# A change to a kernel

A Trainium2 kernel in Tile. Each change is traced through the code before it is run; then its result is given, and at the end why.

## The inputs

From the reference program:

~~~python
kernel_name = 'mk_flamingo_gated_d2_seqx_r4_040c79'
~~~

The reference program's inputs, by name, type and shape:

~~~text
x: float32 [2, 1024, 256]
ctx_768: float32 [2, 154, 192]
g_xattn: float32 [2]
g_ffn: float32 [2]
L0_xattn_Wq: float32 [256, 1024]
L0_xattn_Wk: float32 [192, 1024]
L0_xattn_Wv: float32 [192, 1024]
L0_xattn_Wo: float32 [1024, 256]
L0_xattn_bo: float32 [256]
L0_ffn_W1: float32 [8, 256, 1024]
L0_ffn_b1: float32 [8, 1024]
L0_ffn_W2: float32 [8, 512, 256]
L0_ffn_b2: float32 [8, 256]
L0_ffn_Wr: float32 [256, 8]
L0_ffn_br: float32 [8]
L1_xattn_Wq: float32 [256, 1024]
L1_xattn_Wk: float32 [192, 1024]
L1_xattn_Wv: float32 [192, 1024]
L1_xattn_Wout: float32 [1024, 256]
L1_xattn_bout: float32 [256]
L1_ffn_cn_w1: float32 [256, 256]
L1_ffn_cn_b1: float32 [256]
L1_ffn_cn_w2: float32 [256, 128]
L1_ffn_cn_b2: float32 [128]
L1_ffn_cn_w3: float32 [128, 64]
L1_ffn_cn_b3: float32 [64]
L1_ffn_cn_w4: float32 [64, 1]
L1_ffn_cn_b4: float32 [1]
L1_ffn_gc_w1: float32 [256, 128]
L1_ffn_gc_b1: float32 [128]
L1_ffn_gc_w2: float32 [128, 64]
L1_ffn_gc_b2: float32 [64]
L1_ffn_gc_w3: float32 [64, 1]
L1_ffn_gc_b3: float32 [1]
L1_ffn_adaptive_range: float32 [1]
~~~

## The kernel

This version passes the check below. Parts that the changes do not touch are left out, as marked.

~~~python
import math
from contextlib import ExitStack
import numpy as np
import concourse.bacc as _bacc
import concourse.bass as bass
import concourse.tile as _tile
from concourse import mybir
from concourse._compat import with_exitstack
from concourse.bass_utils import run_bass_kernel_spmd
F32 = mybir.dt.float32
F16 = mybir.dt.float16
I32 = mybir.dt.int32
# ... lines 13 to 15 left out
AX = mybir.AxisListType
PSUM = bass.MemoryType.PSUM
DRAM = bass.MemoryType.DRAM
P = 128
D = 256
NTOK = 2048
NT = NTOK // P
NB = 2
KEYS = 308
UNITS = 8
UPAD = 320
NCH = UNITS * UPAD // P
EPS = 1e-5
NE = 8
# ... lines 30 to 35 stand in the diff
SP = 4096.0
SU = 64.0
class Ordered:
    def __init__(self, tc, engine):
        self.tc, self.engine = tc, engine
# ... lines 41 to 47 left out
class Engines:
    def __init__(self, tc):
        nc = tc.nc
        self.vector = Ordered(tc, nc.vector)
        self.scalar = Ordered(tc, nc.scalar)
        self.gpsimd = Ordered(tc, nc.gpsimd)
        self.tensor = Ordered(tc, nc.tensor)
        self.sync = nc.sync
class Plan:
    def __init__(self):
        self.slots, self.now, self.count = {}, -6, 0
    def at(self, slot, rank, f, *a):
        assert slot >= self.now
        self.slots.setdefault(slot, []).append((rank, self.count, f, a))
        self.count += 1
    def run(self):
        while self.slots:
            todo = self.slots.get(self.now, [])
            while todo:
                todo.sort(key=lambda e: e[:2])
                rank, _, f, a = todo.pop(0)
                f(*a)
            self.slots.pop(self.now, None)
            self.now += 1
# ... lines 72 to 80 stand in the diff
            if act:
                nc.scalar.activation(hi, src, AF.Copy, scale=scale)
            else:
                nc.vector.tensor_scalar_mul(hi, src, scale)
        def low():
            nc.vector.scalar_tensor_tensor(lo, src, scale, hi, ALU.mult, ALU.subtract)
        return high, low
    def split(self, *a, **k):
        for f in self.split_steps(*a, **k):
            f()
    def mm3(self, ps, a, b, first=True, last=True):
        mm = self.nc.tensor.matmul
        mm(ps, a[0], b[0], start=first, stop=False)
        mm(ps, a[0], b[1], start=False, stop=False)
        mm(ps, a[1], b[0], start=False, stop=last)
    def consts(self):
        nc, tc, ins = self.nc, self.tc, self.ins
        cp = self.cp
        g = cp.tile([P, 4], F32, name="gates")
        nc.sync.dma_start(g[:, 0:2], ins["g_xattn"].broadcast_to([P, 2]))
        nc.sync.dma_start(g[:, 2:4], ins["g_ffn"].broadcast_to([P, 2]))
        self.tg = cp.tile([P, 4], F32, name="tgates")
# ... lines 103 to 109 stand in the diff
        rs = pool.tile([P, 1], F32, name=f"{tag}_rs", bufs=bufs)
        xn = pool.tile([P, D], F32, name=f"{tag}_xn", bufs=bufs)
        def moments():
            nc.vector.bn_stats(st, xt)
            nc.vector.bn_aggr(mv, st)
            nc.gpsimd.tensor_scalar(rs, mv[:, 1:2], EPS, 1.0 / (SX * SX), ALU.add, ALU.mult)
            nc.gpsimd.tensor_tensor(rs, rs, self.nhalf, ALU.pow)
        def scale():
            nc.vector.tensor_scalar(xn, xt, mv[:, 0:1], rs, ALU.subtract, ALU.mult)
# ... lines 119 to 125 stand in the diff
        cT = self.ins["ctxT"]
        a = wpool.tile([P, KEYS], F32, name="ctx_a")
        b = wpool.tile([P, KEYS], F32, name="ctx_b")
        nc.sync.dma_start(a, cT[0:P])
        nc.sync.dma_start(b[0:64], cT[P:192])
        nc.sync.dma_start(b[64:128], cT[P:192])
        self.c1 = [pool.tile([P, KEYS], F16, name=f"c1_{i}") for i in range(2)]
        self.c2 = [pool.tile([P, KEYS], F16, name=f"c2_{i}") for i in range(2)]
        def convert():
            self.split(self.c1[0], self.c1[1], a, SX)
            self.split(self.c2[0], self.c2[1], b, SX)
        return convert
    def ctx_weight(self, pool, w, pair, tag, bufs):
        nc = self.nc
        s = slice(pair * D, (pair + 1) * D)
        a = pool.tile([P, D], F32, name="cw_a", bufs=2)
        b = pool.tile([P, D], F32, name="cw_b", bufs=2)
        nc.sync.dma_start(a, w[0:P, s])
        nc.sync.dma_start(b[0:64], w[P:192, s])
        nc.sync.dma_start(b[64:128], w[P:192, s])
        hi, lo, st = (pool.tile([P, D], F16, name=f"{tag}_{n}", bufs=bufs) for n in ("hi", "lo", "st"))
        def convert():
            nc.scalar.activation(hi, a, AF.Copy, scale=SW)
            nc.scalar.activation(st, b, AF.Copy, scale=SW)
            nc.vector.scalar_tensor_tensor(lo, a, SW, hi, ALU.mult, ALU.subtract)
            nc.vector.scalar_tensor_tensor(st[64:128], b[64:128], SW, st[64:128], ALU.mult, ALU.subtract)
        return (hi, lo, st), convert
    def ctx_project(self, o, w, i, k):
        mm = self.nc.tensor.matmul
        hi, lo, st = w
# ... lines 156 to 161 left out
    def pair_jobs(self, dst, w, alloc, batch=None):
        sc = SX / (SX * SW)
        n = KEYS // 2
        ps = {}
        def at_unit(i):
            if isinstance(dst[1], int):
                return [t[:, 2 * dst[1] + i, :KEYS] for t in dst[0]]
            return [t[:, i, :KEYS] for t in dst]
        def project(i):
            ps[i] = alloc()
            self.ctx_project(ps[i][:, :KEYS], w(), i, slice(0, KEYS))
        def place(i):
            self.split(*at_unit(i), ps[i][:, :KEYS], sc)
        def project_b():
            ps[0] = alloc().rearrange("p (i k) -> p i k", i=2)
            for i in range(2):
                self.ctx_project(ps[0][:, i, :n], w(), i, slice(batch * n, (batch + 1) * n))
        def place_b():
            for h in range(2):
                r, k = slice(h * 64, h * 64 + 64), slice(h * n, h * n + n)
                self.split(*(t[r, :, k] for t in dst), ps[0][r, :, :n], sc)
# ... lines 183 to 188 stand in the diff
        nc.sync.dma_start(
            wo, self.ins[f"L{layer}_Wo"][pair * D : (pair + 1) * D].rearrange("(u p) d -> p u d", p=P)
        )
        wos = [wpool.tile([P, 2, D], F16, name=f"{name}_{i}", bufs=bufs) for i in range(2)]
        return wos, lambda: self.split(wos[0], wos[1], wo, SW)
    def u_jobs(self, layer, U, VT, wos, pair, alloc):
        nc = self.nc
        tg = self.tgu[:, layer : layer + 1]
        c0 = pair * 5
        jobs = []
# ... lines 199 to 218 left out
    def wq_pair(self, layer, ws, pair, wpool):
        nc = self.nc
        s = slice(pair * D, (pair + 1) * D)
        w = wpool.tile([P, 2, D], F32, name="wqo", bufs=2)
        nc.sync.dma_start(w, self.ins[f"L{layer}_Wq"][:, s].rearrange("(k p) d -> p k d", p=P))
        return lambda: self.split(ws[0][:, :, s], ws[1][:, :, s], w, SW)
    def open_arena(self, pool):
        self.W1 = [pool.tile([P, NE, 2, 2 * HID], F16, name=f"arena{k}") for k in range(2)]
        a, b = (t.rearrange("p e i h -> p (e i h)") for t in self.W1)
        n = [0, 0]
        def view(f, i, shape):
            size = math.prod(shape)
            v = f[:, n[i] : n[i] + size]
            n[i] += size
            names = "abcd"[: len(shape)]
            return v.rearrange(f"p ({' '.join(names)}) -> p {' '.join(names)}", **dict(zip(names, shape)))
        self.q = [[view(a, 0, (UNITS, 2 * P)) for _ in range(2)] for _ in range(2)]
        self.xT = [view(a, 0, (4, 2 * P)) for _ in range(2)]
# ... lines 237 to 242 stand in the diff
        G = 2 if layer == 0 else 1
        keys = KEYS // G
        c = (0.125 if layer == 0 else 1.5 * 128**-0.5) / (SX * SX)
        pool, xp, psp, pss, pso = pools
        nblk = 2
        xs, Es, sms, pos, pss_t, pss_q = {}, {}, {}, {}, {}, {}
        at = plan.at
# ... lines 250 to 263 stand in the diff
                nc.gpsimd.tensor_tensor(xt, xt, bo, ALU.add)
            return (*steps[:3], turn)
        def project(blk, u0, n):
            xT, q = self.xT[blk % 2], self.q[blk % 2]
            ps = psp.tile([P, 512], F32, name="ps_q")
# ... lines 269 to 301 left out
        def exponent(t, g):
# ... lines 303 to 307 left out
            for j in range(2):
                for h in range(G):
                    i = (2 * g + j) * G + h
                    nc.scalar.activation(
# ... lines 312 to 314 left out
                        bias=nm[:, i : i + 1],
                        scale=c,
                        accum_out=sm[:, i : i + 1],
                    )
        def normalize(t, h):
            nm, sm, rc = sms[t]
            hs = slice(4 * h * G, (4 * h + 4) * G)
            nc.vector.reciprocal(rc[:, hs], sm[:, hs])
            nc.vector.tensor_scalar_mul(rc[:, hs], rc[:, hs], SP)
# ... lines 324 to 334 stand in the diff
            nc.sync.dma_start(
                self.PT[i].rearrange("p i c k -> p (i c) k"),
                self.Pb[i].rearrange("p i u k -> p (i u k)"),
                transpose=True,
            )
        def weighted(t, g):
            b = t // (NT // NB) if nb == 2 else 0
            if g == 0:
                pos[t] = pso.tile([P, 512], F32, name="ps_o")
# ... lines 344 to 373 left out
        steps = {}
        for t in range(NT):
# ... lines 376 to 388 left out
            if t % nblk == 0 and t + nblk < NT:
                for u in range(UNITS):
                    n = s + u + 1 if t else u // 2 + 4
                    at(n, 3, start_q, t // nblk + 1, u, n)
            if t >= 6:
                b = 4 * (t - 5) - 1 + layer
                at(b, 7, begin, t, b)
            if t >= 7:
                at(4 * (t - 6) - 1, 6, load_x, t)
        at(-1, 7, begin, 4, -1)
        at(1, 7, begin, 5, 1)
        for up in range(UNITS // 2):
            at(up - 1, 3.2, first_q, up)
            at(up - 1, 3.4, first_q_out, up)
        def prepare_pair(t):
            steps = [prepare(i) for i in (t, t + 1)]
            for f in zip(*steps):
                for g in f:
                    g()
        at(-5, 0, prepare_pair, 0)
        at(-1, 6, prepare_pair, 2)
    def gated_bias(self, name, gate, pool):
        nc = self.nc
        b = pool.tile([P, D], F32, name=f"gb_{name}")
# ... lines 413 to 419 stand in the diff
            pool = lambda n, b=1, s=es, **k: s.enter_context(tc.tile_pool(name=n, bufs=b, **k))
            psp = pool("a0_psq", 2, space=PSUM)
            pss = pool("a0_pss", 2, space=PSUM)
            pso = pool("a0_pso", 2, space=PSUM)
            kb = ExitStack()
            k0 = pool("a0_kb0", s=kb, side="right")
            k1 = pool("a0_kb1")
            xp = pool("a0_x", 2)
            wk = pool("a0_work")
            stage = [ExitStack()]
            wp = pool("a0_w", s=stage[0])
            new_q = lambda: psp.tile([P, 512], F32, name="ps_q")
            new_o = lambda: pso.tile([P, 512], F32, name="ps_o")
# ... lines 433 to 465 left out
            def v_job(p, b, alloc):
                return self.pair_jobs(VT[p % 2], lambda: W["v", p][0], alloc, b)[0]
            def u_jobs(p, b, alloc):
                return self.u_jobs(0, U[b], VT[p % 2], lambda: W["o", p][0], p, alloc)
            def vu_jobs(b, alloc):
                u = [u_jobs(p, b, alloc) for p in range(QTR)]
                v = [v_job(p, b, alloc) for p in range(QTR)]
                return [v[0], v[1], *u[0], v[2], *u[1], v[3], *u[2], *u[3]]
            self.consts()
            load_k(0)
            bo = self.gated_bias("L0_bo", 0, k1)
            load_x(2)
            load_x(3)
            load_k(1)
            at(-4, 0, ctx_convert)
            at(-3, 0, convert_k, 0)
            for p in range(QTR):
                product, keep = k_job(p, 0, new_q)
                at(p - 2 if p else -3, 3.3, product)
# ... lines 485 to 504 left out
            early = 10 + len(late)
            def clear():
                for t in KT[1]:
                    nc.gpsimd.memset(t, 0.0)
            at(9, 9, clear)
            for t in range(4, 7):
                at(-2, 9, load_x, t)
# ... lines 512 to 585 stand in the diff
            pool = lambda n, b=1, s=es, **k: s.enter_context(tc.tile_pool(name=n, bufs=b, **k))
            psp = pool("a1_psq", 2, space=PSUM)
            pss = pool("a1_pss", 2, space=PSUM)
            pso = pool("a1_pso", 2, space=PSUM)
# ... lines 590 to 596 stand in the diff
                nc.sync.dma_start(x1, x1d[t * P : (t + 1) * P, :])
                xin[t] = [x1]
                for k in range(2):
                    y = xp.tile([P, D], F32, name=f"yg{k}", bufs=7)
# ... lines 601 to 605 left out
            def get_x(t):
                x, *ys = xin.pop(t)
                for k, y in enumerate(ys):
                    xn = x3[:, t, :] if k else xp.tile([P, D], F32, name="xc")
                    nc.vector.scalar_tensor_tensor(xn, y, self.gate[:, k, t : t + 1], x, ALU.mult, ALU.add)
                    x = xn
                return x
            def put_x(t, ps, xb):
                nc.vector.scalar_tensor_tensor(x3[:, t, :], ps, 1.0 / (SP * SU), xb, ALU.mult, ALU.add)
# ... lines 615 to 624 stand in the diff
        nc.sync.dma_start(self.iota, self.ins["c_iota"])
        self.tok = cp.tile([P, NT], F32, name="tok")
        nc.sync.dma_start(self.tok, self.ins["c_tok"])
        self.tri = cp.tile([P, P], F16, name="tri")
        nc.sync.dma_start(self.tri, self.ins["c_tri"])
        self.tri8 = cp.tile([P, NE, NE], F32, name="tri8")
        nc.sync.dma_start(self.tri8, self.ins["c_tri8"])
        self.ones = cp.tile([P, P], F16, name="ones")
# ... lines 633 to 639 left out
        self.logits = cp.tile([P, NT, NE], F32, name="logits")
        self.top = cp.tile([P, NT, NE], F32, name="top")
        self.topi = cp.tile([P, NT, NE], U32, name="topi")
    def side_ps(self, t, pso):
        return self.side if t + 3 < NT else pso.tile([P, 512], F32, name="ps_o")[:, D:]
    def route_tile(self, t, pool, pso, xt, xsd):
        nc = self.nc
        hl = pool.tile([P, 2 * D], F16, name="rhl")
        xT = pool.tile([P, 4, P], F16, name="rxT")
        steps = self.layernorm(pool, xt, hl, "rl", 2)
# ... lines 650 to 663 left out
                        n += 1
        def largest():
            ps = ps_l[0]
            lg = self.logits[:, t, :]
# ... lines 668 to 674 stand in the diff
        HT = NT // NB
        ts = slice(b * HT, (b + 1) * HT)
        if b == 0:
            self.oh = cp.tile([P, 2, NT, NE], F32, name="r_oh")
            self.M = cp.tile([P, NT, NE], F16, name="r_M")
            self.rank = cp.tile([P, 2, NT], F32, name="r_rank")
# ... lines 681 to 746 stand in the diff
        V.tensor_tensor(cum, tiles.unsqueeze(1).broadcast_to([P, NE, NE]), self.tri8, ALU.mult)
        end = st("r_end", [P, NE])
        V.tensor_reduce(end, cum, AX.X, ALU.add)
        beg = st("r_beg", [P, NE])
        V.tensor_tensor(beg, end, tiles, ALU.subtract)
        sel = st("r_selb", [P, 2 * NT, NE])
# ... lines 753 to 759 left out
        V.tensor_reduce(tile, sel, AX.X, ALU.add)
        V.tensor_tensor(tile, tile, self.rhi.rearrange("p k t -> p (k t)"), ALU.add)
        col = st("r_col", [P, 2 * NT, MT], F16)
        V.tensor_tensor(
            col,
            self.iota[:, :MT].unsqueeze(1).broadcast_to([P, 2 * NT, MT]),
# ... lines 766 to 778 stand in the diff
            end.unsqueeze(1).broadcast_to([P, MT, NE]),
# ... lines 780 to 785 stand in the diff
        self.expert = cp.tile([P, MT], I32, name="expert")
        V.tensor_copy(self.expert, ef)
        slot = st("r_slot", [P, 2 * NT])
        V.scalar_tensor_tensor(slot, tile, float(P), self.rlo.rearrange("p k t -> p (k t)"), ALU.mult, ALU.add)
        self.slot = cp.tile([P, 2 * NT], I32, name="slot")
        V.tensor_copy(self.slot, slot)
        d = st("r_d", [P, NT])
        V.tensor_tensor(d, self.top[:, :, 1], self.top[:, :, 0], ALU.subtract)
        nc.scalar.activation(d, d, AF.Exp)
        s1 = st("r_s1", [P, NT])
        V.tensor_scalar_add(s1, d, 1.0)
        V.reciprocal(s1, s1)
        self.gate = cp.tile([P, 2, NT], F32, name="gate")
# ... lines 799 to 805 stand in the diff
        why = "the expert index is clamped to 0..7 when it is made"
        def row(w, e, *rest):
            return w[(slice(None), bass.ds(e, 1), *rest)].rearrange("p o f -> p (o f)")
        live = {}
        def fetch(j):
            xg = pool.tile([P, 2 * D], F16, name="xg", bufs=3)
# ... lines 812 to 827 stand in the diff
            nc.sync.dma_start(L["xT"], L["xg"], transpose=True)
        def hidden(j):
# ... lines 830 to 836 stand in the diff
            )
            xT = L["xT"]
            for half in range(2):
                ps = L[half] = psh.tile([P, HID], F32, name=f"ps_h{half}")
                s = slice(half * HID, (half + 1) * HID)
                for k in range(2):
                    self.mm3(
                        ps,
                        [xT[:, k, :], xT[:, 2 + k, :]],
                        [row(W1[k], e, i, s) for i in range(2)],
                        first=k == 0,
                        last=k == 1,
# ... lines 849 to 860 stand in the diff
            hl = L["hl"] = pool.tile([P, 2, HID], F16, name="m_hl", bufs=2)
            nc.scalar.activation(hl[:, 0], L["g"], AF.Copy, scale=SX / (SX * SW))
        def low(j):
            L = live[j]
            hl = L["hl"]
            nc.vector.scalar_tensor_tensor(hl[:, 1], L["g"], SX / (SX * SW), hl[:, 0], ALU.mult, ALU.subtract)
            L["aT"] = pool.tile([P, 8, P], F16, name="m_aT", bufs=2)
            nc.sync.dma_start(L["aT"], hl.rearrange("p i h -> p (i h)"), transpose=True)
        def output(j):
            L = live[j]
# ... lines 871 to 879 left out
        def store(j):
            L = live.pop(j)
            y = pool.tile([P, D], F32, name="m_y", bufs=3)
            nc.vector.scalar_tensor_tensor(y, L["b"][:, 2 * HID :], SX * SW, L["y"][:, :D], ALU.mult, ALU.add)
            nc.sync.dma_start(ysd[j * P : (j + 1) * P, :], y)
        steps = (
# ... lines 886 to 889 left out
            (low, -2),
            (store, -4),
            (hidden, 0),
            (output, -3),
        )
        for j in range(-3, MT + 4):
# ... lines 896 to 903 stand in the diff
        self.cn["w1"] = [pool.tile([P, 2, 256], F16, name=f"cn_w1_{i}") for i in range(2)]
        self.split(*self.cn["w1"], w, SW)
        for n, kt, m in (("w2", 2, 128), ("w3", 1, 64)):
# ... lines 907 to 925 left out
        for d, n, src in ((self.cn, "b4", "cn_b4"), (self.gc, "b3", "gc_b3")):
# ... lines 927 to 966 left out
        st = pool.tile([P, 6], F32, name="f_st", bufs=4)
        mv = pool.tile([P, 2], F32, name="f_mv", bufs=4)
        rs = pool.tile([P, 1], F32, name="f_rs", bufs=4)
        xn = pool.tile([P, D], F32, name="f_xn")
# ... lines 971 to 998 left out
        V = nc.vector
# ... lines 1000 to 1053 left out
        A = {}
# ... lines 1055 to 1078 left out
        live = {}
# ... lines 1080 to 1092 left out
def kernel_body(ctx, tc, ins, out):
    k = Kern(ctx, tc, ins, out)
    k.cp = ctx.enter_context(tc.tile_pool(name="const", bufs=1))
    dp = ctx.enter_context(tc.tile_pool(name="dram", bufs=1, space=DRAM))
# ... lines 1097 to 1138 stand in the diff
    p = np.arange(P)
    return {
        "c_iota": np.tile(p.astype(np.float32), (P, 1)),
        "c_ident": np.eye(P, dtype=np.float32),
# ... lines 1143 to 1147 left out
def kernel(x, ctx_768, g_xattn, g_ffn, **w):
    f = lambda a: np.ascontiguousarray(np.asarray(a))
    col = lambda a: f(a).reshape(-1, 1)
    row = lambda a: f(a).reshape(1, -1)
# ... lines 1152 to 1164 left out
    for layer in range(2):
# ... lines 1166 to 1175 left out
    ins = {
        n: nc.dram_tensor(f"in_{n}_dram", v.shape, mybir.dt.from_np(v.dtype), kind="ExternalInput").ap()
        for n, v in arrays.items()
    }
# ... lines 1180 to 1185 left out
~~~

## The check

Each version is built for the chip and then run in the instruction-level simulator with its race detector on. The run must end, and the outputs must be finite and agree with the reference within bounds. A version can fail by a data race, a semaphore race, a deadlock, NaN or inf, wrong values, a read of memory that it has not written, or a refusal by the build. The simulator fills memory that was never written with NaN and refuses most reads of bytes that still belong to an earlier tile. Tile gives a tile its slot at its first write; tiles of one tag take their slots in the order in which the code first writes them, while other ready work may be reordered; a deadlock over slots is found when the kernel is built.

## Change 1, to the kernel above

~~~diff
--- before.py
+++ after.py
@@ -30,6 +30,21 @@
 HID = 512
 MT = 2 * NTOK // P + NE - 1
 FGAP = 3
+FC = 12
+POOL2, RAW2 = 2, 6
+POOLROWS = 4
+RH = 58
+TD = 14
+LAST = (0, 1, 2, 3, 5, 6)
+ZS = 3
+KS, KN, VS, VN = -6, 4, -4, 9
+RAWB = 4
+W1S = 71
+WLEAD, WLEAD1 = 3, 1
+WPLAN = [(0, 7, 41, 1, 0)]
+WPLAN += [(0, e, 57 + 2 * i, 1, 0) for i, e in enumerate((0, 1, 4, 5))]
+WPLAN += [(0, 6, 64, 1, 0), (0, 2, 65, 1, 0), (0, 3, 66, 1, 0)]
+WPLAN += [(1, e, W1S + i, 1, 0) for i, e in enumerate((7, 0, 1, 2, 3, 4, 5, 6))]
 QTR = UNITS // 2
 SX = 16.0
 SW = 64.0
@@ -72,9 +87,7 @@
 class Kern:
     def __init__(self, ctx, tc, ins, out):
         self.ctx, self.tc, self.ins, self.out = ctx, tc, ins, out
-        self.nc = self.pinned = Engines(tc)
-    def free_order(self, on):
-        self.nc = self.tc.nc if on else self.pinned
+        self.nc = Engines(tc)
     def split_steps(self, hi, lo, src, scale, act=True):
         nc = self.nc
         def high():
@@ -103,7 +116,7 @@
         nc.scalar.activation(self.tg, g, AF.Tanh)
         self.tgu = cp.tile([P, 2], F32, name="tgu")
         nc.vector.tensor_scalar_mul(self.tgu, self.tg[:, 0:2], SU / (SX * SW))
-    def layernorm(self, pool, xt, hl, tag="ln", bufs=3):
+    def layernorm(self, pool, xt, hl, tag="ln", bufs=3, quick=False):
         nc = self.nc
         st = pool.tile([P, 6], F32, name=f"{tag}_st", bufs=bufs)
         mv = pool.tile([P, 2], F32, name=f"{tag}_mv", bufs=bufs)
@@ -119,7 +132,8 @@
         def high():
             nc.scalar.copy(hl[:, 0:D], xn)
         def low():
-            nc.gpsimd.tensor_tensor(hl[:, D : 2 * D], xn, hl[:, 0:D], ALU.subtract)
+            e = nc.vector if quick else nc.gpsimd
+            e.tensor_tensor(hl[:, D : 2 * D], xn, hl[:, 0:D], ALU.subtract)
         return moments, scale, high, low
     def load_ctx(self, wpool):
         nc, pool = self.nc, self.cp
@@ -183,6 +197,31 @@
         if batch is not None:
             return [(project_b, place_b)]
         return [(lambda: project(0), lambda: place(0)), (lambda: project(1), lambda: place(1))]
+    def context_weights(self, pool):
+        nc = self.nc
+        raw = {n: [pool.tile([P, 1024], F32, name=f"raw_{n}{i}") for i in range(2)] for n in "kv"}
+        raw["o"] = pool.tile([P, UNITS, D], F32, name="raw_o")
+        raw["q"] = pool.tile([P, 2, 1024], F32, name="raw_q")
+        loads = [(raw["o"][:, u : u + 2], self.ins["L1_Wo"][u * P : (u + 2) * P].rearrange("(u p) d -> p u d", p=P)) for u in range(0, UNITS, 2)]
+        loads += [(raw["q"][:, k], self.ins["L1_Wq"][k * P : (k + 1) * P]) for k in range(2)]
+        for n in "kv":
+            w = self.ins[f"L1_W{n}"]
+            loads += [(raw[n][0], w[0:P]), (raw[n][1][0:64], w[P:192]), (raw[n][1][64:128], w[P:192])]
+        def load():
+            if loads:
+                nc.scalar.dma_start(*loads.pop())
+        def convert(pair):
+            s = slice(pair * D, (pair + 1) * D)
+            for n in "kv":
+                hi, lo, st = (t[:, s] for t in self.cw[n])
+                a, b = (t[:, s] for t in raw[n])
+                self.split(hi, lo, a, SW)
+                nc.scalar.activation(st, b, AF.Copy, scale=SW)
+                nc.vector.scalar_tensor_tensor(st[64:128], b[64:128], SW, st[64:128], ALU.mult, ALU.subtract)
+            u = slice(2 * pair, 2 * pair + 2)
+            self.split(self.wo1[0][:, u], self.wo1[1][:, u], raw["o"][:, u], SW)
+            self.split(*(t[:, :, s] for t in self.wq0), raw["q"][:, :, s], SW)
+        return load, convert
     def wo_pair(self, layer, pair, wpool, name, bufs):
         nc = self.nc
         wo = wpool.tile([P, 2, D], F32, name="wqo", bufs=2)
@@ -237,6 +276,9 @@
         self.wq0 = [view(a, 0, (2, 1024)) for _ in range(2)]
         self.Pb = [view(b, 1, (2, UNITS // 2, UPAD)) for _ in range(3)]
         self.PT = [view(b, 1, (2, NCH // 2, P)) for _ in range(3)]
+        n[1] = 0
+        self.cw = {n_: [view(b, 1, (1024,)) for _ in range(3)] for n_ in "kv"}
+        self.wo1 = [view(b, 1, (UNITS, D)) for _ in range(2)]
     def attention(self, layer, KT, U, wq, bo, get_x, put_x, pools, plan, load_x):
         nc = self.nc
         nb = len(KT)
@@ -250,14 +292,14 @@
         if not layer:
             self.nhalf = self.cp.tile([P, 1], F32, name="nhalf")
             nc.gpsimd.memset(self.nhalf, -0.5)
-        for Pt in self.Pb:
-            nc.gpsimd.memset(Pt.rearrange("p i u k -> p (i u) k")[:, :, KEYS:], 0.0)
+        for i, Pt in enumerate(self.Pb):
+            at(ZS + 2 * i if layer else -6, 0, nc.gpsimd.memset, Pt.rearrange("p i u k -> p (i u) k")[:, :, KEYS:], 0.0)
         def prepare(t):
             blk, i = divmod(t, nblk)
             xT = self.xT[blk % 2]
             xt = xs[t] = get_x(t)
             hl = xp.tile([P, 2 * D], F16, name="xhl")
-            steps = self.layernorm(xp, xt, hl)
+            steps = self.layernorm(xp, xt, hl, quick=t < 4)
             def turn():
                 steps[3]()
                 nc.sync.dma_start(xT[:, :, i * P : (i + 1) * P], hl, transpose=True)
@@ -324,11 +366,11 @@
             Ev = Es[t, h].rearrange("p u (g k) -> p (u g) k", g=G)
             nc.gpsimd.tensor_tensor(Ev, Ev, rc[:, hs].unsqueeze(2).broadcast_to([P, 4 * G, keys]), ALU.mult)
         def high(t, h):
-            f = nc.vector.tensor_copy if h and layer == 0 else nc.scalar.copy
+            f = nc.vector.tensor_copy if h and layer == 0 and t < TD else nc.scalar.copy
             f(self.Pb[(2 * t + h) % 3][:, 0, :, :KEYS], Es[t, h])
         def low(t, h):
             Pt = self.Pb[(2 * t + h) % 3]
-            e = nc.gpsimd if h and layer == 0 else nc.vector
+            e = nc.gpsimd if h and layer == 0 and t < TD else nc.vector
             e.tensor_tensor(Pt[:, 1, :, :KEYS], Es.pop((t, h)), Pt[:, 0, :, :KEYS], ALU.subtract)
         def turn_p(t, h):
             i = (2 * t + h) % 3
@@ -413,7 +455,7 @@
         nc.sync.dma_start(b, self.ins[name].broadcast_to([P, D]))
         nc.vector.tensor_scalar_mul(b, b, self.tg[:, gate : gate + 1])
         return b
-    def layer0_attention(self, x_in, x_out, xsd, wd, KT1, U1, right):
+    def layer0_attention(self, x_in, x_out, xsd, bias, right, rows):
         nc, tc = self.nc, self.tc
         plan = Plan()
         with ExitStack() as es:
@@ -512,74 +554,34 @@
             def next_stage():
                 stage[0].close()
                 stage[0] = ExitStack()
-                stage[1:] = [pool("a0_stage", s=stage[0])]
+                stage[1:] = [pool("a0_stage", RAWB, s=stage[0])]
             at(early, 9, next_stage)
-            def weight_steps(src, dst, high, low):
+            def weight_steps(k, e, high, low, on_pool):
                 T = {}
-                def load():
-                    T["w"] = stage[1].tile(list(src.shape), F32, name="raw", bufs=2)
-                    nc.scalar.dma_start(T["w"], src)
-                    T["h"] = stage[1].tile([P, 2, *src.shape[1:]], F16, name="halves", bufs=3)
-                def store():
-                    nc.scalar.dma_start(dst, T["h"])
-                at(max(high - 2, early), 9.5, load)
-                at(high, 4, lambda: self.split_steps(T["h"][:, 0], T["h"][:, 1], T["w"], SW)[0]())
-                at(low, 4, lambda: self.split_steps(T["h"][:, 0], T["h"][:, 1], T["w"], SW)[1]())
-                at(low + 1, 3, store)
-            slot = -(-early // 4) * 4
-            for i in range(3 * NE):
-                k, e = divmod(i, NE)
-                if i < 2 * NE:
-                    src = self.ins["L0_W1"][e, k * P : (k + 1) * P, :]
-                else:
-                    src = self.ins["L0_W2"][e].rearrange("(k p) d -> p k d", p=P)
-                dst = wd[k, :, e]
-                if k == 2:
-                    dst = dst.rearrange("p i (k d) -> p i k d", d=D)
-                weight_steps(src, dst, slot + 1 + i % 2, slot + 3 + i % 2)
-                slot += 4 * (i % 2)
+                def fetch():
+                    T["hi"], T["lo"] = self.expert_matrix(k, e, self.W1[k], stage[1], on_pool)
+                at(high - (WLEAD if k != 1 else WLEAD1), 9.5, fetch)
+                at(high, 4.1, lambda: T["hi"]())
+                at(low, 4.1, lambda: T["lo"]())
+            for k, e, slot, lag, on_pool in WPLAN:
+                weight_steps(k, e, slot, slot + lag, on_pool)
             def swap():
                 kb.close()
-                p = pool("k1", s=right, side="right")
-                KT1[:] = [p.tile([P, UNITS, KEYS], F16, name=f"KT1_{i}") for i in range(2)]
-                U1[:] = [p.tile([P, NCH, D], F16, name=f"U1_{i}") for i in range(2)]
+                bias[:] = [pool("bias", s=right, side="right").tile([P, NE, 2 * HID + D], F32, name="bias")]
+                self.row = pool("row", s=rows, side="right").tile([P, 2, NT, P], F16, name="row")
+            def load_bias(e):
+                nc.sync.dma_start(bias[0][:, e], self.ins["L0_b"][e : e + 1].broadcast_to([P, 2 * HID + D]))
+            for e in range(NE):
+                at(40 + 2 * e, 9.8, load_bias, e)
             at(4 * (NT // NB - 1) + 8 + 3, 9, swap)
-            VT1 = []
-            def load_1(p):
-                if p == 0:
-                    stage.append(pool("a0_stage1", s=stage[0]))
-                    VT1[:] = [stage[2].tile([P, 2, UPAD], F16, name=f"VT1_{i}") for i in range(2)]
-                    for t in VT1:
-                        nc.gpsimd.memset(t[:, :, KEYS:], 0.0)
-                wp = stage[2]
-                W["k", p] = self.ctx_weight(wp, self.ins["L1_Wk"], p, "k", 1)
-                W["v", p] = self.ctx_weight(wp, self.ins["L1_Wv"], p, "v", 1)
-                W["o", p] = self.wo_pair(1, p, wp, "wo", 1)
-            def convert_1(p):
-                W["k", p][1]()
-                W["v", p][1]()
-                W["o", p][1]()
-            pending = [lambda: None]
-            for p in range(QTR):
-                s = 59 + 4 * p
-                at(s, 9, load_1, p)
-                at(s + 2, 4.5, convert_1, p)
-                jobs = self.pair_jobs([KT1, p], lambda p=p: W["k", p][0], new_q)
-                jobs += self.pair_jobs([VT1, 0], lambda p=p: W["v", p][0], new_q)
-                jobs += self.u_jobs(1, U1, VT1, lambda p=p: W["o", p][0], p, new_q)
-                for i, (product, keep) in enumerate(jobs):
-                    n = s + 3 + i // 2
-                    at(n, 3.6 + 0.02 * i, product)
-                    at(n, 3.61 + 0.02 * i, pending[-1])
-                    pending.append(keep)
-            at(n + 1, 3.6, pending[-1])
-            at(58, 3.6, self.route_half, 0, xp, new_q)
+            for i, f in enumerate(self.route_half(0, xp, new_q)):
+                at(RH + i, (3.9, 3.6, 3.9)[i], f)
+            for i in range(NT):
+                at(RH + 3 + i, 5.5, lambda i=i: self.route_row(i % 2, i // 2, nc.gpsimd))
             self.attention(0, KT, U, self.wq0, bo, xin.pop, put_x, (wk, xp, psp, pss, pso), plan, load_x)
-            for e in range(NE):
-                at(65 + e, 9, lambda e=e: nc.sync.dma_start(self.W1[0][:, e], wd[0, :, e]))
             plan.run()
             stage[0].close()
-    def layer1_attention(self, x1d, ysd, KT, U, wq, x3, o, sums):
+    def layer1_attention(self, x1d, ysd, x3, o, sums, cpool):
         nc, tc = self.nc, self.tc
         plan = Plan()
         with ExitStack() as es:
@@ -590,7 +592,40 @@
             kp = pool("a1_k")
             xp = pool("a1_x", 2)
             wk = pool("a1_work")
-            bo = self.gated_bias("L1_bo", 1, kp)
+            KT = [kp.tile([P, UNITS, KEYS], F16, name=f"KT1_{i}") for i in range(2)]
+            U = [kp.tile([P, NCH, D], F16, name=f"U1_{i}") for i in range(2)]
+            VT = [[kp.tile([P, 2, UPAD], F16, name=f"VT1_{j}_{i}") for i in range(2)] for j in range(2)]
+            for v in VT:
+                for t in v:
+                    nc.gpsimd.memset(t[:, :, KEYS:], 0.0)
+            new_q = lambda: psp.tile([P, 512], F32, name="ps_q")
+            new_o = lambda: pso.tile([P, 512], F32, name="ps_o")
+            at = plan.at
+            def cw(n, p):
+                return [t[:, p * D : (p + 1) * D] for t in self.cw[n]]
+            kj = [self.pair_jobs([KT, p], lambda p=p: cw("k", p), new_q) for p in range(QTR)]
+            vj = [self.pair_jobs([VT[p % 2], 0], lambda p=p: cw("v", p), new_o) for p in range(QTR)]
+            uj = [
+                self.u_jobs(1, U, VT[p % 2], lambda p=p: [w[:, 2 * p : 2 * p + 2] for w in self.wo1], p, new_o)
+                for p in range(QTR)
+            ]
+            last = None
+            for i, (product, keep) in enumerate(j for js in kj for j in js):
+                sl = KS + i // KN
+                at(sl, 0.1 + 0.02 * i, product)
+                if last:
+                    at(sl, 0.11 + 0.02 * i, last)
+                last = keep
+            at(sl, 0.13 + 0.02 * i, last)
+            jobs = [*vj[0], *vj[1], *uj[0], *vj[2], *uj[1], *vj[3], *uj[2], *uj[3]]
+            last = None
+            for i, (product, keep) in enumerate(jobs):
+                sl = VS + i * VN // 20
+                at(sl, 3.7 + 0.02 * i, product)
+                if last:
+                    at(sl, 3.71 + 0.02 * i, last)
+                last = keep
+            at(sl + 1, 2.6, last)
             xin = {}
             def load_x(t):
                 x1 = xp.tile([P, D], F32, name="x1", bufs=7)
@@ -615,10 +650,26 @@
                 return self.ffn_tile(t, xp, pso, x3[:, t, :], o, sums)
             load_x(0)
             load_x(1)
-            self.attention(1, [KT], [U], wq, bo, get_x, put_x, (wk, xp, psp, pss, pso), plan, load_x)
+            bo = self.gated_bias("L1_bo", 1, kp)
+            at(FC, 9, self.ffn_consts, cpool, kp)
+            self.attention(1, [KT], [U], self.wq0, bo, get_x, put_x, (wk, xp, psp, pss, pso), plan, load_x)
             for t in range(2, 7):
-                plan.at(-3, t, load_x, t)
+                at(-6 if t < 4 else -5, 9, load_x, t)
             plan.run()
+    def expert_matrix(self, k, e, dst, pool, on_pool):
+        nc = self.nc
+        w = pool.tile([P, 2 * HID], F32, name="raw")
+        if k < 2:
+            nc.sync.dma_start(w, self.ins["L0_W1"][e, k * P : (k + 1) * P, :])
+        else:
+            src = self.ins["L0_W2"][e].rearrange("(k p) d -> p k d", p=P)
+            nc.sync.dma_start(w.rearrange("p (k d) -> p k d", d=D), src)
+        def high():
+            nc.scalar.activation(dst[:, e, 0], w, AF.Copy, scale=SW)
+        def low():
+            f = nc.gpsimd if on_pool else nc.vector
+            f.scalar_tensor_tensor(dst[:, e, 1], w, SW, dst[:, e, 0], ALU.mult, ALU.subtract)
+        return high, low
     def moe_consts(self):
         nc, cp = self.nc, self.cp
         self.iota = cp.tile([P, P], F32, name="iota")
@@ -668,7 +719,8 @@
             nc.vector.scalar_tensor_tensor(lg, ps[:, :NE], 1.0 / (SX * SW), self.br, ALU.mult, ALU.add)
             nc.vector.max(self.top[:, t, :], lg)
             nc.vector.max_index(self.topi[:, t, :], self.top[:, t, :], lg)
-        return tuple(zip((1, 2, 3, 4, 11, 12), (4, 4, 4, 6, 3, 4), (*steps[:3], turn, logits, largest)))
+        when = (1, 2, 3, 4, 11, 12) if t + 3 < NT else LAST
+        return tuple(zip(when, (4, 4, 4, 6, 3, 4), (*steps[:3], turn, logits, largest)))
     def route_half(self, b, pool, alloc):
         nc, cp = self.nc, self.cp
         V = nc.vector
@@ -681,66 +733,72 @@
             self.rhi = cp.tile([P, 2, NT], F32, name="r_hi")
             self.rlo = cp.tile([P, 2, NT], F32, name="r_lo")
         oh, M = self.oh[:, :, ts, :], self.M[:, ts, :]
-        idx = pool.tile([P, 2, HT], F32, name="r_idx")
-        V.tensor_copy(idx, self.topi[:, ts, 0:2].rearrange("p t k -> p k t"))
-        for k in range(2):
-            V.tensor_tensor(
-                oh[:, k],
-                idx[:, k, :].unsqueeze(2).broadcast_to([P, HT, NE]),
-                self.iota[:, :NE].unsqueeze(1).broadcast_to([P, HT, NE]),
-                ALU.is_equal,
-            )
-        V.tensor_tensor(M, oh[:, 0], oh[:, 1], ALU.add)
-        ps = alloc()[:, : HT * NE]
-        mm = nc.tensor.matmul
-        flat = M.rearrange("p t e -> p (t e)")
-        mm(ps, self.tri, flat, start=True, stop=False)
-        if b:
-            for t in range(HT):
-                before = self.M[:, t, :].unsqueeze(1).broadcast_to([P, HT, NE])
-                mm(ps.rearrange("p (t e) -> p t e", e=NE), self.ones, before, start=False, stop=False)
-        for s in range(1, HT):
-            mm(ps[:, s * NE :], self.ones, flat[:, : (HT - s) * NE], start=False, stop=s == HT - 1)
-        sel = pool.tile([P, 2, HT, NE], F32, name="r_sel")
-        for k in range(2):
-            V.tensor_tensor(sel[:, k], oh[:, k], ps.rearrange("p (t e) -> p t e", e=NE), ALU.mult)
-        rank, hi, lo = (t[:, :, ts] for t in (self.rank, self.rhi, self.rlo))
-        V.tensor_reduce(rank, sel, AX.X, ALU.add)
-        ri = pool.tile([P, 2, HT], I32, name="r_i")
-        V.tensor_copy(ri, rank)
-        V.tensor_single_scalar(ri, ri, 7, ALU.logical_shift_right)
-        V.tensor_copy(hi, ri)
-        V.scalar_tensor_tensor(lo, hi, -float(P), rank, ALU.mult, ALU.add)
-    def route_rows(self, b, e):
-        for k in range(2):
-            for t in range(b * NT // NB, (b + 1) * NT // NB):
-                e.tensor_scalar(
-                    self.row[:, k, t, :],
-                    self.iota,
-                    self.rlo[:, k, t : t + 1],
-                    self.tok[:, t : t + 1],
+        ps = {}
+        def chosen():
+            idx = pool.tile([P, 2, HT], F32, name="r_idx")
+            V.tensor_copy(idx, self.topi[:, ts, 0:2].rearrange("p t k -> p k t"))
+            for k in range(2):
+                V.tensor_tensor(
+                    oh[:, k],
+                    idx[:, k, :].unsqueeze(2).broadcast_to([P, HT, NE]),
+                    self.iota[:, :NE].unsqueeze(1).broadcast_to([P, HT, NE]),
                     ALU.is_equal,
-                    ALU.mult,
                 )
+            V.tensor_tensor(M, oh[:, 0], oh[:, 1], ALU.add)
+        def before():
+            o = ps[0] = alloc()[:, : HT * NE]
+            mm = nc.tensor.matmul
+            flat = M.rearrange("p t e -> p (t e)")
+            mm(o, self.tri, flat, start=True, stop=False)
+            if b:
+                for t in range(HT):
+                    first = self.M[:, t, :].unsqueeze(1).broadcast_to([P, HT, NE])
+                    mm(o.rearrange("p (t e) -> p t e", e=NE), self.ones, first, start=False, stop=False)
+            for s in range(1, HT):
+                mm(o[:, s * NE :], self.ones, flat[:, : (HT - s) * NE], start=False, stop=s == HT - 1)
+        def ranks():
+            sel = pool.tile([P, 2, HT, NE], F32, name="r_sel")
+            for k in range(2):
+                V.tensor_tensor(sel[:, k], oh[:, k], ps[0].rearrange("p (t e) -> p t e", e=NE), ALU.mult)
+            rank, hi, lo = (t[:, :, ts] for t in (self.rank, self.rhi, self.rlo))
+            V.tensor_reduce(rank, sel, AX.X, ALU.add)
+            ri = pool.tile([P, 2, HT], I32, name="r_i")
+            V.tensor_copy(ri, rank)
+            V.tensor_single_scalar(ri, ri, 7, ALU.logical_shift_right)
+            V.tensor_copy(hi, ri)
+            V.scalar_tensor_tensor(lo, hi, -float(P), rank, ALU.mult, ALU.add)
+        return chosen, before, ranks
+    def route_row(self, k, t, e):
+        e.tensor_scalar(
+            self.row[:, k, t, :],
+            self.iota,
+            self.rlo[:, k, t : t + 1],
+            self.tok[:, t : t + 1],
+            ALU.is_equal,
+            ALU.mult,
+        )
     def route(self, pool, alloc):
         nc, cp = self.nc, self.cp
         V = nc.vector
         st = lambda n, shape, dt=F32: pool.tile(shape, dt, name=n)
-        self.row = st("r_row", [P, 2, NT, P], F16)
-        self.route_rows(0, nc.gpsimd)
-        self.route_half(1, pool, alloc)
+        c128 = st("r_c128", [P, NT])
+        V.tensor_scalar_mul(c128, self.iota[:, :NT], float(P))
+        chosen, before, ranks = self.route_half(1, pool, alloc)
+        chosen()
         pc = alloc()
         for t in range(NT):
             nc.tensor.matmul(pc[:, :NE], self.ones, self.M[:, t, :], start=t == 0, stop=t == NT - 1)
+        before()
         cmp = st("r_cmp", [P, NE, NT])
-        c128 = st("r_c128", [P, NT])
-        V.tensor_scalar_mul(c128, self.iota[:, :NT], float(P))
         V.tensor_tensor(
             cmp,
             pc[:, :NE].unsqueeze(2).broadcast_to([P, NE, NT]),
             c128.unsqueeze(1).broadcast_to([P, NE, NT]),
             ALU.is_gt,
         )
+        ranks()
+        for i in range(POOLROWS):
+            self.route_row(i % 2, (NT + i) // 2, nc.gpsimd)
         tiles = st("r_tiles", [P, NE])
         V.tensor_reduce(tiles, cmp, AX.X, ALU.add)
         cum = st("r_cum", [P, NE, NE])
@@ -766,13 +824,14 @@
             tile.unsqueeze(2).broadcast_to([P, 2 * NT, MT]),
             ALU.is_equal,
         )
-        self.route_rows(1, V)
+        for i in range(POOLROWS, NT):
+            self.route_row(i % 2, (NT + i) // 2, V)
         pi = alloc()
-        row = self.row.rearrange("p k t r -> p (k t) r")
-        for c in range(2 * NT):
-            nc.tensor.matmul(pi[:, :MT], row[:, c, :], col[:, c, :], start=c == 0, stop=c == 2 * NT - 1)
-        self.source = cp.tile([P, MT], I32, name="source")
-        V.tensor_copy(self.source, pi[:, :MT])
+        order = [(k, t) for t in range(NT) for k in range(2)]
+        for n, (k, t) in enumerate(order):
+            nc.tensor.matmul(
+                pi[:, :MT], self.row[:, k, t, :], col[:, k * NT + t, :], start=n == 0, stop=n == 2 * NT - 1
+            )
         ecmp = st("r_ecmp", [P, MT, NE])
         V.tensor_tensor(
             ecmp,
@@ -780,6 +839,8 @@
             self.iota[:, :MT].unsqueeze(2).broadcast_to([P, MT, NE]),
             ALU.is_le,
         )
+        self.source = cp.tile([P, MT], I32, name="source")
+        V.tensor_copy(self.source, pi[:, :MT])
         ef = st("r_ef", [P, MT])
         V.tensor_reduce(ef, ecmp, AX.X, ALU.add)
         V.tensor_scalar_min(ef, ef, float(NE - 1))
@@ -799,7 +860,7 @@
         g = self.tg[:, 2:3]
         V.tensor_scalar(self.gate[:, 0, :], s1, g, 1.0 / (SX * SW), ALU.mult, ALU.mult)
         V.tensor_tensor(self.gate[:, 1, :], self.gate[:, 0, :], d, ALU.mult)
-    def experts(self, pool, psh, psy, W2, xsd, ysd):
+    def experts(self, pool, psh, psy, W2, bias, xsd, ysd, load, convert):
         nc = self.nc
         W1 = self.W1
         ET = mybir.EngineType
@@ -812,16 +873,7 @@
             nc.gpsimd.indirect_dma_start(
                 xg, None, xsd, bass.IndirectOffsetOnAxis(self.source[:, j : j + 1], 0)
             )
-            e = self.tc.nc.values_load(
-                self.expert[0:1, j : j + 1],
-                engines=[ET.SP],
-                min_val=0,
-                max_val=NE - 1,
-                skip_runtime_bounds_check_because=why,
-            )
-            bias = pool.tile([P, 2 * HID + D], F32, name="bias", bufs=5)
-            nc.sync.dma_start(bias, self.ins["L0_b"][bass.ds(e, 1), :].broadcast_to([P, 2 * HID + D]))
-            live[j] = {"xg": xg, "b": bias}
+            live[j] = {"xg": xg}
         def turn(j):
             L = live[j]
             L["xT"] = pool.tile([P, 4, P], F16, name="xgT", bufs=3)
@@ -830,7 +882,7 @@
             L = live[j]
             e = L["e"] = self.tc.nc.values_load(
                 self.expert[0:1, j : j + 1],
-                engines=[ET.PE],
+                engines=[ET.PE, ET.DVE],
                 min_val=0,
                 max_val=NE - 1,
                 skip_runtime_bounds_check_because=why,
@@ -849,12 +901,13 @@
                     )
         def gate(j):
             L = live[j]
+            b = L["b"] = row(bias, L["e"], slice(None))
             a = pool.tile([P, HID], F32, name="m_a", bufs=2)
-            nc.vector.scalar_tensor_tensor(a, L["b"][:, :HID], SX * SW, L[0], ALU.mult, ALU.add)
+            nc.vector.scalar_tensor_tensor(a, b[:, :HID], SX * SW, L[0], ALU.mult, ALU.add)
             sl = pool.tile([P, HID], F32, name="m_s", bufs=2)
             nc.scalar.activation(sl, a, AF.Silu, scale=1.0 / (SX * SW))
             g = L["g"] = pool.tile([P, HID], F32, name="m_g", bufs=2)
-            nc.vector.scalar_tensor_tensor(g, L["b"][:, HID : 2 * HID], SX * SW, L[1], ALU.mult, ALU.add)
+            nc.vector.scalar_tensor_tensor(g, b[:, HID : 2 * HID], SX * SW, L[1], ALU.mult, ALU.add)
             nc.gpsimd.tensor_tensor(g, g, sl, ALU.mult)
         def high(j):
             L = live[j]
@@ -896,8 +949,12 @@
             for f, d in steps:
                 if 0 <= j + d < MT:
                     f(j + d)
+            if j >= 8:
+                load()
+            if j >= MT:
+                convert(j - MT)
     def ffn_consts(self, pool, wpool):
-        nc, ins = self.tc.nc, self.ins
+        nc, ins = self.nc, self.ins
         self.cn = {}
         w = wpool.tile([P, 2, 256], F32, name="cnr_w1")
         nc.sync.dma_start(w, ins["cn_w1"].rearrange("(k p) m -> p k m", p=P))
@@ -1097,42 +1154,40 @@
     x1d = dp.tile([NTOK, D], F32, name="x1d")
     xsd = dp.tile([NTOK, 2 * D], F16, name="xsd")
     ysd = dp.tile([MT * P, D], F32, name="ysd")
-    wd = dp.tile([3, P, NE, 2, 2 * HID], F16, name="wd")
-    KT1, U1, wq1 = [], [], []
-    right = ExitStack()
+    bias = []
+    right, rows = ExitStack(), ExitStack()
     with ExitStack() as es:
         pool = lambda n, b=1, s=es, **a: s.enter_context(tc.tile_pool(name=n, bufs=b, **a))
         k.open_arena(ctx.enter_context(tc.tile_pool(name="arena", bufs=1)))
-        k.layer0_attention(ins["x"], x1d, xsd, wd, KT1, U1, right)
-        nc = k.nc
-        nc.sync.dma_start(k.W1[1], wd[1])
+        k.layer0_attention(ins["x"], x1d, xsd, bias, right, rows)
         W2 = pool("w2").tile([P, NE, 2, 2 * HID], F16, name="W2")
-        nc.sync.dma_start(W2, wd[2])
-        wq1 += [
-            right.enter_context(tc.tile_pool(name=f"wq1_{i}", bufs=1, side="right")).tile([P, 2, 1024], F16, name=f"wq1_{i}")
-            for i in range(2)
-        ]
         with ExitStack() as es2:
             rp = pool("route", s=es2)
+            wp = pool("raw2", RAW2, s=es2)
             psr = pool("psr", 3, s=es2, space=PSUM)
-            k.free_order(True)
+            halves = [k.expert_matrix(2, e, W2, wp, e < POOL2) for e in range(NE)]
+            for high, low in halves:
+                high()
+            for _, low in halves[:POOL2]:
+                low()
             k.route(rp, lambda: psr.tile([P, 512], F32, name="ps_r"))
-            for p in range(QTR):
-                k.wq_pair(1, wq1, p, rp)()
-            k.free_order(False)
+            for _, low in halves[POOL2:]:
+                low()
+            silu = rp.tile([P, 1], F32, name="silu")
+            k.nc.scalar.activation(silu, k.tg[:, 0:1], AF.Silu)
+        rows.close()
         psh = pool("psh", 2, space=PSUM)
         psy = pool("psy", 2, space=PSUM)
-        k.experts(pool("moe"), psh, psy, W2, xsd, ysd)
+        load, convert = k.context_weights(pool("raw1"))
+        k.experts(pool("moe"), psh, psy, W2, bias[0], xsd, ysd, load, convert)
+    right.close()
     with ExitStack() as es:
         pool = lambda n, b=1, **a: es.enter_context(tc.tile_pool(name=n, bufs=b, **a))
-        cpool = pool("ffn_c")
+        cpool = pool("ffn_c", side="right")
         x3 = cpool.tile([P, NT, D], F32, name="x3")
         sums = cpool.tile([P, 2, NT], F32, name="f_sums")
-        with tc.tile_pool(name="ffn_raw", bufs=1) as wp:
-            k.ffn_consts(cpool, wp)
         o = [[cpool.tile([P, 512], F32, name=f"f_o{b}_{i}") for i in range(2)] for b in range(4)]
-        k.layer1_attention(x1d, ysd, KT1, U1, wq1, x3, o, sums)
-        right.close()
+        k.layer1_attention(x1d, ysd, x3, o, sums, cpool)
         psp = pool("ffn_ps", 8, space=PSUM)
         k.ffn(pool("ffn", 3), psp, o, sums, x3, out)
 def const_inputs():
~~~

### Trace

1. Hunks in order.
 - Constants: `WPLAN`, `RAWB`, `RAW2`, `W1S`, `KS`, `VS`, `ZS` and others.
 - `free_order` is removed, so routing uses the ordered engines; `ffn_consts` now takes `self.nc`, the ordered engines too.
 - `layernorm` gets `quick`; `context_weights` is new (five raw names, 12 DMAs, conversion into arena views).
 - `open_arena` adds `cw` and `wo1` over `Pb` and `PT`; the `Pb` pad memsets become plan entries; `TD` moves engines for t = 14, 15.
 - Layer 0 converts W1 straight into the arena, loads `bias` and allocates `row` on the right side, and splits `route_half` into three.
 - Layer 1 builds KT, VT and U itself and delays `ffn_consts`.
 - `expert_matrix` is new; `LAST` retimes routing for t >= 13; row construction and the source matmul are reordered.
 - `experts` reads a resident bias by register; `kernel_body` rearranges pools.

2. Arena a in layer 0. One expert spans 2*1024 = 2048 elements. `q` takes four views of 2048 (experts 0 to 3), `xT` two of 1024 (expert 4), `wq0` two of 2048 (5 and 6). Expert 7, at 14336, is unused, so slot 41 is safe for it. The last projection is for block 7, from t = 12; if s = 4t it occupies 49 to 56. Block 6's q, experts 0 and 1, serves tiles 12 and 13; writes come at 57 and 59. `xT` is written over at 61, `wq0` at 63 and 64, block 7's q at 65 and 66. Tiles 14 and 15 would take scores up to about 63. The lines giving s are left out, but the spacing agrees with every printed slot.

3. Arena b in layer 0. `Pb` spans 0..7679 and `PT` 7680..15359. Slot 71 writes expert 7 (14336..16383), touching only `PT[2]`, last used by 2t+h = 29, which is t = 14. Experts 0 to 6 follow at 72 to 78. With s = 4t, tile 14 is finished by 71, and tile 15's last products come at 72, before `PT[0]` and `PT[1]` are written from 75 on. This closes.

4. Can the four `raw` slots deadlock? Fetches: 38, 54, 56, 58, 60, 61, 62, 63, then 70 to 77. Lows: 42, 58, 60, 62, 64, 65, 66, 67, then 72 to 79. Fetch 60 reuses low 42; 61 reuses 58; 62 reuses 60; 63 reuses 62 (rank 9.5 at a later slot); 70 reuses 64; 74 reuses 72. Each release is traced first.

5. `raw2` has six slots and eight tiles. All eight loads are traced before any low. Loads 6 and 7 need raw 0 and raw 1 back. `for _, low in halves[:POOL2]: low()` releases these on gpsimd; low(0) needs only load 0 and high(0), and neither follows load 6 on an ordered engine, since `self.sync = nc.sync` is not wrapped. Scalar waits at high(6), but high(0) and high(1) precede it. Eight minus six equals `POOL2`; no cycle. The operands are SBUF, so gpsimd reaches them; the Trainium skill does not say whether Pool takes this two-op form.

6. Space in layer 0's tail. Old: KT1 and U1 9856+20480 = 30336, raw 8192, halves 12288, stage1 about 15872: 66688. New: bias 8*1280*4 = 40960, row 8192, raw 16384: 65536. Not larger.

7. Space in `experts`: arena 65536, W2 32768, bias 40960, raw1 16384+8192+8192 = 32768, moe 3072+3072+4096*5+3072 = 29696. Sum 201728. The Trainium skill's SBUF page gives about 208 KiB, leaving about 11,100. Printed constants: c1 and c2 2464, iota 512, tok 64, tri, tri8 and ones 768, logits, top and topi 1536, oh 1024, M 256, rank, hi and lo 384, source, expert, slot and gate about 568, small ones about 50: near 7.6 KB. About 3.5 KB remains for the router constants in left-out lines. `rows.close()` runs before this, so row's 8192 does not count. Tight but within the limit on printed lines.

8. Routing half 0. The three parts run at 58, 59, 60. `ps[0]` comes from `ps_q` at 59 and is read at 60; q projections are over by then. `route_row` runs at 61..76 with t = i//2 = 0..7, after `rlo` at 60 and `row` at 39. Half 1 covers t = (16+i)//2 = 8..15: Pool does i = 0..3, vector 4..15. All 32 rows exist before the source matmul, which pairs `row[:, k, t]` with column k*NT+t. `psr` has three slots for pc, ps and pi.

9. `LAST` has six entries, in increasing order. Late logits take `ps_o`, freed one slot later by `largest`; two slots suffice beside one weighted tile.

10. Bias by register: `engines=[ET.PE, ET.DVE]` supplies both users, since PE indexes W1 and vector indexes bias. `gate` sets `L["b"]` before `store` (-4) uses it. All eight rows are loaded at slots 40..54.

11. `context_weights`: `load()` starts at j = 8, so the 12 loads end at j = 19; `convert` runs at j = 39..42. The last `hidden` is j = 38, so W1 is dead when `cw`, `wo1` and `wq0` are written. Pair p covers units 2p and 2p+1, matching the earlier (u p) layout. Every half of every raw tile is loaded first.

12. Layer 1 overlays: cw k 0..3071, v 3072..6143, wo1 6144..10239. K jobs run at -6 and -5. With three U jobs a pair (five chunks, two a bank) there are 20 jobs: v3 is at slot 1, the last u at -4+8 = 4, the last keep at 5. Memsets at 3, 5 and 7 hit `Pb[0]` (k, dead), `Pb[1]` (k and v, dead after 1) and `Pb[2]` (v and wo1, dead after 4). `PT[0]` covers 7680..10239, including pair 3 of wo1 read at slots 3 and 4. Does `turn_p(0, 0)` come before that? The slot line is left out; the pad for that turn is zeroed at 3, which places the turn at 3 or later, and normalize, high and low must come first. Nothing printed shows it early.

13. VT alternation: order v0 v1 u0 v2 u1 v3 u2 u3 with each keep one product behind. v2's first keep falls after all u0 products; u1 starts after v1's last keep; u3 starts after v3's. Two `ps_o` slots cover one pending plus one new tile.

14. `ffn_consts` at slot 12 makes `self.cn`. `ffn_tile`'s reading lines are left out, but tile 0's output lands at slot 14 and its steps follow. Right-side pools close as row, bias, then `ffn_c` opens: nested properly.

15. Forecast: no fault stands on the printed lines. The riskiest new access is `PT[0]` over `wo1`, supported by `sl = VS + i * VN // 20` ending at slot 4; next are the experts' space and the Pool operation. The version most likely passes.

Verdict before the run: it passes the check (chance of passing: 77 in 100).

### Result

The version was refused by the build.

~~~text
ValueError: I-4293: Engine Pool is invalid for TensorScalarPtr instruction. Must be DVE. A scalar_tensor_tensor runs only on the Vector engine (DVE), and the compiler refuses the program. Use nc.vector.scalar_tensor_tensor
  line 1237, in kernel: kernel_body(tc, ins, out)
  line 1172, in kernel_body: low()
  line 671, in low: f.scalar_tensor_tensor(dst[:, e, 1], w, SW, dst[:, e, 0], ALU.mult, ALU.subtract)
  line 59, in call: ins = f(*a, **k)
~~~

## Trying a fix

The message says that Pool cannot run `scalar_tensor_tensor`, which only the Vector engine takes. Line 671 is the `low` of `expert_matrix`, called from line 1172, the loop over `halves[:POOL2]`. There `e < POOL2` passes `on_pool` as true for experts 0 and 1, so `f` is `nc.gpsimd`. The change added that choice; step 5 left open whether Pool takes the form. Every `WPLAN` entry has 0 in its last place, so the W1 conversions stay on vector, and no other printed line sends this instruction to Pool. A repair that keeps the two conversions on Pool has to supply `w * SW - hi` in forms Pool runs. Scaling `w` in place with `tensor_scalar`, then subtracting with `tensor_tensor`, keeps the two conversions off vector. `layernorm` already uses both forms on Pool; sending `low` to vector would drop that part of the change.

~~~diff
--- before.py
+++ after.py
@@ -668,6 +668,9 @@
             nc.scalar.activation(dst[:, e, 0], w, AF.Copy, scale=SW)
         def low():
-            f = nc.gpsimd if on_pool else nc.vector
-            f.scalar_tensor_tensor(dst[:, e, 1], w, SW, dst[:, e, 0], ALU.mult, ALU.subtract)
+            if on_pool:
+                nc.gpsimd.tensor_scalar(w, w, SW, 1.0, ALU.mult, ALU.mult)
+                nc.gpsimd.tensor_tensor(dst[:, e, 1], w, dst[:, e, 0], ALU.subtract)
+            else:
+                nc.vector.scalar_tensor_tensor(dst[:, e, 1], w, SW, dst[:, e, 0], ALU.mult, ALU.subtract)
         return high, low
     def moe_consts(self):
~~~

Both Pool forms already stand in the kernel, and multiplying by 64 is exact, so the low halves keep their values. The in-place write to `w` waits for `high`, which reads it; that read precedes loads 6 and 7 on scalar, so the six `raw2` slots still turn over. No space is added. The remaining risk is a fault the refusal hid: the space total in `experts`, the register-indexed bias, or left-out lines of layer 1. Chance of passing: 72 in 100.

The patched version passed the check.

The run confirms that Pool takes both replacement instructions, that the check passes and that the refusal hid no second fault that the check finds; the patched version was not run on a chip. The patch cures the fault and keeps both conversions on Pool, at two instructions each and with raw `w` overwritten. Mending the `low` line to always use `nc.vector` would give up that part. The forecast's "loads 6 and 7 on scalar" is false: `expert_matrix` loads with `nc.sync.dma_start`; `high` runs on scalar.

## Why change 1 failed

The deciding rule comes from the message: an engine choice is valid only if that engine has the instruction, and this one exists on the Vector engine alone. The builder applies the rule as each instruction is created, before any scheduling. In the earlier passing kernel the same subtraction went through `split_steps`, whose low half is fixed to `nc.vector.scalar_tensor_tensor`, so no flag could move it to Pool.

On a chip. The build refuses this version, so no program exists and nothing reaches a chip.

The trace in hindsight. Step 5 went wrong. It reached the very call, checked that the SBUF operands are within gpsimd's reach, left open whether Pool takes the two-op form, and moved on. Step 15 then carried "the Pool operation" only as a residual risk behind a pass. Its slot argument for `raw2` is not contradicted: the patched version, with the same loads and the same order of highs and lows, passed.

The printed code gave a strong hint. Every `scalar_tensor_tensor` printed in the earlier passing kernel is on `nc.vector`, while its printed gpsimd calls that compute are `memset`, `tensor_scalar` and `tensor_tensor`. `f.scalar_tensor_tensor` is the first printed use of that form on Pool. That pattern does not prove the rule, but it made this the leading fault candidate.

Step 1 also miscounts: `context_weights` makes six raw tiles (two each for k and v, plus o and q), not five. The byte sum in step 7 includes all six and is right.

To carry over. When a change makes the engine of an instruction selectable, check for each reachable choice that the engine has that instruction, apart from whether it can reach the operands.
